# A change to a kernel

A Trainium2 kernel in raw Bass. Each change is traced through the code before it is run; then its result is given, and at the end why.

## The inputs

From the reference program:

~~~python
kernel_name = 'mk_cond_resid_d2_seqx_r4_aac9f7'
~~~

The reference program's inputs, by name, type and shape:

~~~text
x: float32 [8, 512, 256]
cond_256: float32 [8, 64]
L0_cond_Wqkv: float32 [768, 256]
L0_cond_bqkv: float32 [768]
L0_cond_Wout: float32 [256, 256]
L0_cond_bout: float32 [256]
L0_cond_Wc1: float32 [256, 320]
L0_cond_bc1: float32 [256]
L0_cond_Wc2: float32 [16, 256]
L0_cond_bc2: float32 [16]
L0_cond_We1: float32 [256, 64]
L0_cond_be1: float32 [256]
L0_cond_We2: float32 [256, 256]
L0_cond_be2: float32 [256]
L0_cond_ln_g: float32 [256]
L0_cond_ln_b: float32 [256]
L1_cond_rms_w: float32 [256]
L1_cond_wg_W: float32 [256, 8]
L1_cond_wg_b: float32 [8]
L1_cond_gg_W: float32 [64, 8]
L1_cond_gg_b: float32 [8]
L1_cond_W1: float32 [8, 256, 512]
L1_cond_b1: float32 [8, 512]
L1_cond_W2: float32 [8, 512, 512]
L1_cond_b2: float32 [8, 512]
L1_cond_W3: float32 [8, 512, 256]
L1_cond_b3: float32 [8, 256]
~~~

## The kernel

This version passes the check below. Parts that the changes do not touch are left out, as marked.

~~~python
import math
from contextlib import ExitStack
import numpy as np
import concourse.bass as bass
from concourse import mybir
P = 128
B, S, E = 8, 512, 256
H, HD = 16, 16
CD = 64
NX, M = 8, 512
T = B * S
ET = E // P
TT = S // P
G = 4
NG = H // G
HW = 32
SUM = HD
# ... lines 18 to 29 left out
TS = 256
TILES_MAX = 2 * T // TS + NX - 1
CAP = T + TS
ROW = E + 16
VW = E + HD
CW, DEST = E, E + NX
PADS = (S + TS) // P
WEIGHTS = (ET + M // P) * M + M // P * E
LAYERS = {"w1": (0, M), "w2": (ET * M, M), "w3": ((ET + M // P) * M, E)}
HALF = WEIGHTS // 2
QUARTER = WEIGHTS // 4
WSCALE = 16.0
MT = M // P
SUB = TS // P
# ... lines 44 to 50 left out
I32 = mybir.dt.int32
# ... lines 52 to 66 left out
PACKS = {
    "small": ("bq", "bk", "be1", "bc1", "rms_w", "boc", "wg", "gate_b", "bc2", "wc2", "ident", "count", "dest", "tri", "upto",
              "b1", "b2"),
    "cond": ("cT", "we1", "wc1c", "gg"),
    "norm": ("be2", "ln_g", "ln_b"),
    "coh": ("wc1x", "wv"),
    "field": ("woT", "we2"),
}
def packed():
    inside = {n for names in PACKS.values() for n in names}
    shapes = {n: s for n, s in SHAPES.items() if n not in inside}
    for name, names in PACKS.items():
        shapes[name] = [SHAPES[names[0]][0], sum(math.prod(SHAPES[n][1:]) for n in names)]
# ... lines 80 to 87 stand in the diff
        def sb(name, shape, dt=F32):
            return ctx.enter_context(nc.sbuf_tensor(name, shape, dt))
        banks = [ctx.enter_context(nc.psum_tensor(f"bank{i}", [P, 512], F32)) for i in range(8)]
        xs = nc.dram_tensor("xs", [NX * CAP + TS, ROW], F32).ap()
        parts_dram = nc.dram_tensor("parts_dram", [2, 2 * E, S], F16).ap()
        model(nc, ctx, dram, sb, banks, xs, parts_dram, out)
def shaped(flat, shape):
    names = "abcd"[:len(shape) - 1]
    sizes = dict(zip(names[1:], shape[2:]))
    return flat if len(names) == 1 else flat.rearrange(f"p ({' '.join(names)}) -> p {' '.join(names)}", **sizes)
def carve(flat, at, shape):
    size = int(np.prod(shape[1:]))
    return shaped(flat[0:shape[0], at:at + size], shape)
def after(engine, semaphore, count):
    if not (isinstance(count, int) and count == 0):
        engine.wait_ge(semaphore, count)
SHIFTS_AT = {14: (0, 1), 2: (1, 0), 6: (2, 0), 10: (3, 0)}
PLAN = {
# ... lines 106 to 116 left out
    11: [("at", 0, 0)],
    12: [("pj", 1, 2), ("count", 0, -1)],
    13: [("ot", 2, 0), ("pj", 3, 2)],
# ... lines 120 to 126 stand in the diff
LEAD = 6
FIRST, LAST = -28, B * SLOTS
FINAL = (B - 1) * SLOTS
# ... lines 130 to 134 left out
PROJECTIONS = (0, 2, 1, 3)
# ... lines 136 to 153 left out
    order = [t for s in range(FIRST, LAST) for t in shift_task(s) + tasks(s)]
# ... lines 155 to 163 left out
def model(nc, ctx, dram, sb, banks, xs, parts_dram, out):
    def sem(name):
        return ctx.enter_context(nc.semaphore(name))
    arena = sb("arena", [P, NX, 2, WEIGHTS], F16)
    def room(first, last):
        return arena[:, first:last, :, :].rearrange("p r c n -> p (r c n)")
    raw = sb("raw", [P, 2, HALF])
# ... lines 171 to 182 stand in the diff
    parts = carve(second, 0, [P, 2, 2 * ET, S])
    x_high, x_low = carve(second, 4 * ET * S, [P, 2, ET, S]), carve(second, 6 * ET * S, [P, 2, ET, S])
    q, k = (arena[:, 2:4, c, :].rearrange("p r (i n) -> p r i n", n=S) for c in range(2))
    pr = carve(room(4, 6).bitcast(F32), 0, [P, TT, G, S])
    sixth, seventh = room(6, 7).bitcast(F32), room(7, 8).bitcast(F32)
    v, att = carve(sixth, 0, [P, 2, TT, H + 1, SUM + 1]), carve(sixth, 2 * TT * (H + 1) * (SUM + 1), [P, TT, E])
    fv, attT = carve(seventh, 0, [P, TT, E]), carve(seventh, TT * E, [P, ET, S])
    xr = carve(seventh, TT * E + ET * S, [P, TT, E + NX])
    raw_words = raw[:, :, :].rearrange("p r n -> p (r n)")
    high, low, at = {}, {}, 0
# ... lines 193 to 196 left out
    lg = carve(raw_words, at // 2, [B, S])
    owned = [carve(raw_words, at // 2 + S, [P, EARLY, NX]), carve(raw_words, 0, [P, TILES_MAX + 2, 2 * NX])]
    product_of = [carve(raw_words, at // 2 + S + EARLY * NX, [P, EARLY, NX]),
                  carve(raw_words, 2 * NX * (TILES_MAX + 2), [P, TILES_MAX + 2, 2 * NX])]
    early = hh[0][:, :, :, :].rearrange("p r m n -> p (r m n)").bitcast(F32)
    crep = early[0:CD, :].rearrange("c (b p) -> c b p", p=P)
    vhalf = early[:, 0:2 * E].rearrange("p (t h d) -> p t h d", t=2, d=HD)
# ... lines 204 to 225 stand in the diff
            at += math.prod(SHAPES[n][1:])
    wgr = sb("wgr", [P, ET, NX])
    gbias = sb("gbias", [P, B, NX])
    cbias = sb("cbias", [P, ET, B])
    e1 = sb("e1", [P, ET, B])
    fpT = sb("fpT", [P, ET, B])
    st = sb("st", [B, 8])
    fa = sb("fa", [P, TT, B])
# ... lines 234 to 237 left out
    coh = sb("coh", [P, 2, TT, H])
# ... lines 239 to 247 left out
        sb(n, [P, TT]) for n in ("best_logit", "total", "inverse", "first_key", "second_key"))
# ... lines 249 to 253 left out
    NO = TILES_MAX + 2
    icount = sb("icount", [P, NX], I32)
# ... lines 256 to 258 left out
    order = sb("order", [P, NX], I32)
    used, number, wide = sb("used", [P, NO]), sb("number", [P, NO]), sb("wide", [P, NO])
    tables = [{n: sb(f"{n}{c}", [P, size], I32) for n in ("expert", "rank", "row")} for c, size in enumerate((EARLY, NO))]
    def entry(name, i):
# ... lines 263 to 269 stand in the diff
    fp_set = sem("fp_set")
    x_hi, x_lo = sem("x_hi"), sem("x_lo")
    parts_high, parts_done = sem("parts_high"), sem("parts_done")
    parts_out, stack_in = sem("parts_out"), sem("stack_in")
    lower_out, lower_in = sem("lower_out"), sem("lower_in")
    a_ready, a_read, b_ready, b_read = sem("a_ready"), sem("a_read"), sem("b_ready"), sem("b_read")
    mx_split, shift_in = sem("mx_split"), sem("shift_in")
    slots_free, out_copied = sem("slots_free"), sem("out_copied")
    misc_ready, misc_read = [sem("ready0"), sem("ready1")], [sem("read0"), sem("read1")]
    z_ready, ez_ready, coh_set = sem("z_ready"), sem("ez_ready"), sem("coh_set")
    fv_set, faded, xr_ready = sem("fv_set"), sem("faded"), sem("xr_ready")
    gates_kept = sem("gates_kept")
    squares, logit_link, logits_set, gate_exp = sem("squares"), sem("logit_link"), sem("logits_set"), sem("gate_exp")
    best_set, hot_set, row_link, picked_set = sem("best_set"), sem("hot_set"), sem("row_link"), sem("picked_set")
    v_set, vhalf_set, vpart_set = sem("v_set"), sem("vhalf_set"), sem("vpart_set")
    marked, placed, scattered = sem("marked"), sem("placed"), sem("scattered")
    slot_set = sem("slot_set")
    rows_kept, ends_set, filled = sem("rows_kept"), sem("ends_set"), sem("filled")
    link = sem("link")
    raw_in = [sem("raw_half0"), sem("raw_half1")]
    tile_in, tile_turned, tile_hi, tile_lo = sem("tile_in"), sem("tile_turned"), sem("tile_hi"), sem("tile_lo")
    made = [sem(f"layer{i}") for i in range(3)]
# ... lines 292 to 298 stand in the diff
    early_set, late_set = sem("early_set"), sem("late_set")
    a_bank, b_bank, pv_bank, misc = banks[0:3], banks[3:5], banks[5], banks[6:8]
    layer, t_bank, y_bank = [banks[1:3], banks[3:5]], banks[0], banks[5]
    bias = [w["b1"], w["b2"]]
    block = ctx.enter_context(nc.Block())
    def turns(engine, body):
# ... lines 305 to 307 left out
        with engine.Fori(0, (TILES_MAX - UNROLLED) // 2) as pair:
# ... lines 309 to 317 left out
        side, no = USES[t]
        engine.wait_ge(misc_read[side], no + 1)
    @block.sync
    def _(sp):
        def load(names, done):
            for n in names:
                sp.dma_start(w[n][tuple(slice(None) for _ in w[n].shape)], dram[n]).then_inc(done, 16)
        def load_x(b):
            sp.dma_start(xT[:, :, :], dram["xT"][:, :, b * S:(b + 1) * S]).then_inc(x_in, 16)
        def write_parts(n, b):
            i, done = PROJECTIONS[n], lower_out if b == 0 and n < 2 else parts_out
# ... lines 329 to 332 left out
            for c in range(2):
                sp.dma_start(parts_dram[c][i * P:(i + 1) * P, :], parts[:, c, i, :]).then_inc(done, 16)
# ... lines 335 to 345 left out
        def read_stack(b, j, pairs, done):
            for half in range(2):
                r = slice(half * ROW_HALF + j * HD, half * ROW_HALF + (j + 1) * HD)
                for stack, c, first in ((q, Q_PARTS[j], 0), (k, K_PARTS[j], E)):
                    here = parts_dram[c][first:first + E, :].rearrange("(i two d) n -> two d i n", two=2, d=HD)
                    sp.dma_start(stack[r, b % 2, pairs, :], here[half][:, pairs, :]).then_inc(done, 16)
# ... lines 352 to 451 left out
        for par in range(2):
# ... lines 453 to 457 left out
    def _(pool):
# ... lines 459 to 476 left out
        def field_values(b):
# ... lines 478 to 480 left out
            nc.gpsimd.tensor_tensor(fv[:, :, :], vsum[:, None, :].to_broadcast([P, TT, E]),
                                    fa[:, :, b:b + 1].to_broadcast([P, TT, E]), ALU.mult).then_inc(fv_set, 1)
        def bias_values(i, b):
            evicted(pool, ("v", i, b))
            pool.wait_ge(boc_set, 3)
            if i == 0 and b == 0:
                pool.wait_ge(third_in, 16 * len(THIRD_LOADS))
            here = v[:, b % 2, i, :, 0:HD]
            nc.gpsimd.tensor_tensor(here, here, bvx[:, :].rearrange("p (h d) -> p h d", d=HD), ALU.add).then_inc(v_set, 1)
        def sum_values(b):
# ... lines 491 to 495 left out
            nc.gpsimd.tensor_tensor(vpart[:, :].rearrange("p (h d) -> p h d", d=HD), vhalf[:, 0, :, :], vhalf[:, 1, :, :],
                                    ALU.add).then_inc(vpart_set, 1)
        def scale_logits(b):
            n = 3 * b
            pool.wait_ge(squares, TT * (b + 1))
            nc.gpsimd.tensor_scalar(ms[:, :], ssq[:, :], 1.0 / E, 1e-6, ALU.mult, ALU.add).then_inc(logit_link, 1)
# ... lines 502 to 508 left out
            nc.gpsimd.tensor_tensor(logit[:, :, :], logit[:, :, :], gbias[:, b:b + 1, :].to_broadcast([P, TT, NX]),
                                    ALU.add).then_inc(logits_set, 1)
        def lower_logits(b):
            pool.wait_ge(best_set, b + 1)
            nc.gpsimd.tensor_tensor(logit[:, :, :], logit[:, :, :], best_logit[:, :, None].to_broadcast([P, TT, NX]),
                                    ALU.subtract).then_inc(logits_set, 1)
        def mark(b):
            pool.wait_ge(hot_set, b + 1)
            nc.gpsimd.tensor_tensor(both[:, :, :], hot[:, 0, :, :], hot[:, 1, :, :], ALU.add).then_inc(marked, 1)
# ... lines 518 to 528 left out
        def keep_gate_inputs(b):
            pool.wait_ge(xr_in, 16 * (b + 1))
            pool.wait_ge(third_in, 16 * len(THIRD_LOADS))
            pool.wait_ge(v_set, TT * (b + 1))
            nc.gpsimd.tensor_copy(xr[:, :, E:E + NX], v[:, b % 2, :, H, 0:NX]).then_inc(gates_kept, 1)
        def add_out_bias(i):
            nc.gpsimd.tensor_tensor(xr[:, i, 0:E], xr[:, i, 0:E], w["bo"][:, :], ALU.add).then_inc(xr_ready, 1)
# ... lines 536 to 539 left out
            pool.wait_ge(row_link, 2 * b + 2)
        def scatter(first, last):
            for n in range(first, last):
# ... lines 543 to 559 stand in the diff
        nc.gpsimd.memset(ssq[:, :], 0.0).then_inc(cleared, 1)
        nc.gpsimd.memset(ones16[:, :], 1.0).then_inc(cleared, 1)
        nc.gpsimd.memset(power[:, :], -0.5).then_inc(cleared, 1)
        nc.gpsimd.memset(bvx[:, E + NX:VW], 0.0).then_inc(cleared, 1)
        nc.gpsimd.memset(high["wv"][:, :, E + NX:VW], 0.0).then_inc(cleared, 1)
        nc.gpsimd.memset(low["wv"][:, :, E + NX:VW], 0.0).then_inc(cleared, 1)
        pool.wait_ge(second_in, 16 * len(SECOND_LOADS))
# ... lines 567 to 569 left out
        for s in range(FIRST, LAST):
            b, at = s // SLOTS, s % SLOTS
            if at == 1 and 0 <= b < B:
                evicted(pool, ("coh", 0, b))
                nc.gpsimd.tensor_scalar(z[:, :, :], z[:, :, :], -88.0, None, ALU.max).then_inc(z_ready, 1)
            if at == 2:
                if 0 <= b - 1 < B:
                    fade(1, b - 1)
                if 0 <= b < B:
                    pool.wait_ge(ez_ready, b + 1)
                    nc.gpsimd.tensor_scalar(coh[:, b % 2, :, :], ez[:, :, :], 1e-8 / KEEP, (1.0 + 1e-8) / KEEP,
                                            ALU.mult, ALU.add).then_inc(coh_set, 1)
# ... lines 582 to 588 stand in the diff
            if at == 8:
                if 0 <= b - 1 < B:
                    scale_logits(b - 1)
                if 0 <= b < B:
# ... lines 593 to 619 left out
        take_hidden(0, 0, 0)
        def body(i, par, nth):
            now = i if isinstance(i, int) else None
            take_hidden(0, i + 1, 1 - par)
            if now == 1:
# ... lines 625 to 637 stand in the diff
                mark(B - 1)
            elif now == 7:
                weigh_rows(B - 1)
# ... lines 641 to 646 left out
            elif now == 10:
                scatter(4, 6)
            elif now == 11:
# ... lines 650 to 657 stand in the diff
        def a_tile(s, n):
            h = s // TT % NG * G + head_of(n, True)
            at, par, no = s % TT, s // SLOTS % 2, s * G + n
# ... lines 661 to 666 left out
            r = slice(h % 2 * ROW_HALF, h % 2 * ROW_HALF + STACK)
            nc.tensor.matmul(a_bank[no % A_RING][:, :], q[r, par, h // 2, at * P:(at + 1) * P], k[r, par, h // 2, :],
                             start=True, stop=True).then_inc(a_ready, 1)
        def b_tile(s, n):
            h = s // TT % NG * G + n
            at, par, no = s % TT, s // SLOTS % 2, s * G + n
# ... lines 673 to 679 left out
        def pv(s):
            g, jt, par = s // TT % NG, s % TT, s // SLOTS % 2
# ... lines 682 to 684 left out
            if s % SLOTS == 0:
                pe.wait_ge(cleared, 11)
                pe.wait_ge(bank_cleared, 1)
                pe.wait_ge(v_set, TT * (s // SLOTS + 1))
            for h in range(G):
                last = nc.tensor.matmul(pv_bank[HW * h:HW * h + SUM + 1, :], v[:, par, jt, g * G + h, :], pr[:, jt, h, :],
                                        start=(jt == 0), stop=(jt == TT - 1), tile_position=(0, HW * h))
            last.then_inc(slots_free, 1)
        def inputs_ready(t):
            what, i, b = t
            if what in ("pj", "c1", "v"):
                pe.wait_ge(x_lo, b + 1)
# ... lines 697 to 699 left out
            if what in ("pj", "c1", "v"):
                pe.wait_ge(w_low, 1 + SPLIT.index("wc1x" if what == "c1" else "wv" if what == "v" else
                                                  "wq" if i < ET else "wk"))
# ... lines 703 to 711 stand in the diff
            elif what == "field":
                evicted(pe, ("fpT", 0, 0))
                pe.wait_ge(third_in, 16 * len(THIRD_LOADS))
            elif what == "fa":
                pe.wait_ge(field_set, 1)
            elif what == "coh":
                evicted(pe, ("c1", 0, b))
                evicted(pe, ("c1", 1, b))
                pe.wait_ge(third_in, 16 * len(THIRD_LOADS))
# ... lines 721 to 729 left out
            elif what == "op":
# ... lines 731 to 733 left out
                pe.wait_ge(third_in, 16 * len(THIRD_LOADS))
# ... lines 735 to 737 left out
        def thirds(out_ap, wh, wl, xh, xl, first, last, swap):
            for n, (wp, xp) in enumerate(((wh, xh), (wl, xh), (wh, xl))):
                a, c = (xp, wp) if swap else (wp, xp)
                done = nc.tensor.matmul(out_ap, a, c, start=(first and n == 0), stop=(last and n == 2),
                                        skip_group_check=True)
            return done
        def turned(m, src):
            for t in range(TT):
                last = nc.tensor.transpose(m[:, t * P:(t + 1) * P], src(t), w["ident"][:, :])
            return last
        def product(t):
# ... lines 749 to 753 left out
            if what in ("pj", "c1"):
                n = "wc1x" if what == "c1" else "wq" if i < ET else "wk"
                f = slice(i % ET * P, (i % ET + 1) * P)
                for e in range(ET):
                    last = thirds(m[:, :], high[n][:, e, f], low[n][:, e, f], x_high[:, b % 2, e, :], x_low[:, b % 2, e, :],
                                  e == 0, e == ET - 1, False)
            elif what == "v":
                r = slice(i * P, (i + 1) * P)
                for e in range(ET):
                    last = thirds(m[:, 0:VW], high["wv"][:, e, :], low["wv"][:, e, :], x_high[:, b % 2, e, r],
                                  x_low[:, b % 2, e, r], e == 0, e == ET - 1, True)
            elif what == "cond":
                for f in range(ET):
                    nc.tensor.matmul(m[:, f * B:(f + 1) * B], w["we1"][:, f * P:(f + 1) * P], w["cT"][:, :],
                                     start=(f == 0), stop=True, skip_group_check=True)
                    last = nc.tensor.matmul(m[:, (ET + f) * B:(ET + f + 1) * B], w["wc1c"][:, f * P:(f + 1) * P],
                                            w["cT"][:, :], start=False, stop=True, skip_group_check=True)
            elif what == "wog":
# ... lines 772 to 775 left out
                for e in range(ET):
                    last = nc.tensor.matmul(m[:, ET * NX:(ET + 1) * NX], bocr[:, e, :], wgr[:, e, :],
                                            start=False, stop=(e == ET - 1), skip_group_check=True)
            elif what == "gg":
                for c in range(B):
                    last = nc.tensor.matmul(m[:, c * NX:(c + 1) * NX], crep[:, c, :], w["gg"][:, :],
                                            start=(c == 0), stop=True, skip_group_check=True)
            elif what == "fp":
                for e in range(ET):
                    last = nc.tensor.matmul(m[0:B, 0:E], e1[:, e, :], w["we2"][:, e, :], start=(e == 0), stop=(e == ET - 1))
            elif what == "fpT":
                for e in range(ET):
                    last = nc.tensor.transpose(m[:, e * B:(e + 1) * B], fp[:, e * P:(e + 1) * P], w["ident"][0:B, 0:B])
            elif what == "field":
                for e in range(ET):
                    last = nc.tensor.matmul(m[0:B, :], fpT[:, e, :], w["pe"][:, e, :], start=(e == 0), stop=(e == ET - 1))
            elif what == "fa":
                for t2 in range(TT):
                    last = nc.tensor.transpose(m[:, t2 * B:(t2 + 1) * B], lg[:, t2 * P:(t2 + 1) * P], w["ident"][0:B, 0:B])
            elif what == "coh":
                for t2 in range(TT):
                    for e in range(ET):
                        last = nc.tensor.matmul(m[:, t2 * H:(t2 + 1) * H], hT[:, e, t2 * P:(t2 + 1) * P],
                                                w["wc2"][:, e, :], start=(t2 == 0 and e == 0), stop=(e == ET - 1),
                                                skip_group_check=True)
            elif what == "vs":
                last = nc.tensor.matmul(m[:, 0:E], ones[:, :], vpart[:, :], start=True, stop=True)
            elif what == "mt":
                turned_shift = m[0:G, 0:S // 2].bitcast(F16)
                for t2 in range(TT):
                    last = nc.tensor.transpose(turned_shift[:, t2 * P:(t2 + 1) * P], mxp[:, i % 2, t2, :], ident[:, :])
            elif what == "ot":
                last = turned(m, lambda t2: oT[:, t2 * P:(t2 + 1) * P])
            elif what == "at":
                last = turned(m, lambda t2: att[:, t2, i * P:(i + 1) * P])
            elif what == "op":
                for e in range(ET):
                    last = nc.tensor.matmul(m[:, 0:E + NX], attT[:, e, i * P:(i + 1) * P], wox[:, e, :],
                                            start=(e == 0), stop=(e == ET - 1))
            elif what == "count":
                marks = both[:, :, :].rearrange("p t e -> p (t e)")
                nc.tensor.matmul(m[:, 0:TT * NX], tri16[:, :], marks, start=True, stop=True, skip_group_check=True)
                for t2 in range(1, TT + 1):
                    last = nc.tensor.matmul(m[:, t2 * NX:(TT + 1) * NX], ones16[:, :], marks[:, 0:(TT + 1 - t2) * NX],
                                            start=False, stop=(t2 == TT), skip_group_check=True)
            last.then_inc(misc_ready[side], 1)
        def turn(i):
            pe.wait_ge(tile_in, (i + 1) * 16)
            after(pe, tile_lo, i)
            for e in range(ET):
                for s in range(SUB):
                    last = nc.tensor.transpose(t_bank[:, (e * SUB + s) * P:(e * SUB + s + 1) * P],
                                               x_tile[:, s, e * P:(e + 1) * P], w["ident"][:, :])
            last.then_inc(tile_turned, 1)
        def weights(name, part, e, k, cols):
            first, width = LAYERS[name]
            at = first + k * width + cols.start
            return arena[:, bass.ds(e, 1), part, at:at + cols.stop - cols.start].rearrange("p a n -> p (a n)")
        def hidden(which, i, par, e):
# ... lines 835 to 839 left out
            for m in range(MT):
                if m % 2 == 0 and not (isinstance(i, int) and i == 0):
                    pe.wait_ge(full_set[which], (i - 1) * MT + m + 2)
                out = layer[which][m // 2][:, m % 2 * TS:(m % 2 + 1) * TS]
                c = slice(m * P, (m + 1) * P)
                for k in range(K):
                    if which == 1 and m == 0:
                        pe.wait_ge(lo[0], i * MT + k + 1)
                    ah, al = (xh[:, k, :], xl[:, k, :]) if which == 0 else (hh[0][:, par, k, :], hl[0][:, par, k, :])
                    for n, (a, part) in enumerate(((ah, 0), (ah, 1), (al, 0))):
                        last = nc.tensor.matmul(out, weights(name, part, e, k, c), a,
                                                start=(k == 0 and n == 0),
                                                stop=(k == K - 1 and n == 2), skip_group_check=True)
                last.then_inc(made[which], 1)
        def final(i, par, e):
            after(pe, y_made, i)
            for s in range(SUB):
                r = slice(s * P, (s + 1) * P)
                for k in range(MT):
                    if s == 0:
                        pe.wait_ge(lo[1], i * MT + k + 1)
                    ah, al = hh[1][:, par, k, r], hl[1][:, par, k, r]
                    for n, (a, part) in enumerate(((ah, 0), (ah, 1), (al, 0))):
                        last = nc.tensor.matmul(y_bank[:, s * E:(s + 1) * E], a,
# ... lines 864 to 866 left out
            last.then_inc(made[2], 1)
# ... lines 868 to 892 left out
        def body(i, par, nth):
            now = i if isinstance(i, int) else None
            next_rank = rank_of(i + 1)
            if now is not None and i + 1 < NX:
# ... lines 897 to 903 stand in the diff
            if now == 1:
# ... lines 905 to 911 stand in the diff
        final(TILES_MAX - 1, (TILES_MAX - 1) % 2, rank_of(TILES_MAX - 1))
    @block.scalar
    def _(act):
# ... lines 915 to 918 left out
        def split_weights(n):
            act.wait_ge(*((first_in, 16 * len(FIRST_LOADS)) if n in FIRST_LOADS else (third_in, 16 * len(THIRD_LOADS))))
            nc.scalar.activation(high[n][:, :, 0:E], w[n][:, :, :], ACT.Copy, scale=PSCALE).then_inc(w_high, 1)
        def split_x(b):
# ... lines 923 to 926 left out
            nc.scalar.activation(x_high[:, b % 2, :, :], xT[:, :, :], ACT.Copy).then_inc(x_hi, 1)
        def take(t):
            what, i, b = t
            if what == "pj":
                m, done = ready(t)
                if b == 0:
                    act.wait_ge(second_in, 16 * len(SECOND_LOADS))
                after(act, parts_done, 4 * b)
                nc.scalar.activation(full[:, i, :], m[:, :], ACT.Identity, scale=1.0 / PSCALE,
                                     bias=w["bq" if i < ET else "bk"][:, i % ET:i % ET + 1]).then_inc(done, 1)
            elif what == "c1":
                m, done = ready(t)
                nc.scalar.activation(hT[:, i, :], m[:, :], ACT.Tanh, scale=1.0 / PSCALE,
                                     bias=cbias[:, i, b:b + 1]).then_inc(done, 1)
            elif what == "v":
                m, done = ready(t)
# ... lines 943 to 945 left out
                nc.scalar.activation(v[:, b % 2, i, :, 0:HD], m[:, 0:VW].rearrange("p (h d) -> p h d", d=HD), ACT.Copy,
                                     scale=1.0 / PSCALE).then_inc(done, 1)
            elif what == "at":
                m, done = ready(t)
                nc.scalar.activation(attT[:, i, :], m[:, :], ACT.Copy).then_inc(done, 1)
            elif what == "cond":
                m, done = ready(t)
                for f in range(ET):
                    nc.scalar.activation(e1[:, f, :], m[:, f * B:(f + 1) * B], ACT.Relu, bias=w["be1"][:, f:f + 1])
                for f in range(ET):
                    last = nc.scalar.activation(cbias[:, f, :], m[:, (ET + f) * B:(ET + f + 1) * B], ACT.Identity,
                                                bias=w["bc1"][:, f:f + 1])
                last.then_inc(done, 1)
            elif what == "field":
                m, done = ready(t)
                act.wait_ge(max_set, 1)
                nc.scalar.activation(lg[:, :], m[0:B, :], ACT.Exp, bias=st[:, 5:6], accum_out=st[:, 6:7]).then_inc(done, 1)
        def copy_out(s):
# ... lines 964 to 968 left out
            nc.scalar.activation(oT[:, :], pv_bank[:, :], ACT.Copy).then_inc(out_copied, 1)
# ... lines 970 to 979 left out
        def weigh(b):
            act.wait_ge(logits_set, 2 * b + 2)
            nc.scalar.activation(gate[:, :, :], logit[:, :, :], ACT.Exp).then_inc(gate_exp, 1)
        def split_quarter(rank, c):
            act.wait_ge(raw_in[c // 2], 16 * (rank + 1))
            if (rank, c) == (0, 0):
                act.wait_ge(parts_out, written_before(B))
                act.wait_ge(x_lo, B)
# ... lines 988 to 990 left out
            nc.scalar.activation(arena[:, rank, 0, c * QUARTER:(c + 1) * QUARTER], raw_quarter(c), ACT.Copy, scale=WSCALE)\
                .then_inc(split_hi, 1)
        def take_turned(i):
            act.wait_ge(tile_turned, i + 1)
            after(act, made[0], i * MT)
            nc.scalar.activation(xh[:, :, :].rearrange("p e n -> p (e n)"), t_bank[:, :], ACT.Copy).then_inc(tile_hi, 1)
        def take_hidden(which, i, par, splits=None):
# ... lines 998 to 1015 stand in the diff
                split_weights("wc1x")
                split_weights("wv")
            if scored(s):
# ... lines 1019 to 1023 left out
            if at == 10 and 0 <= b - 1 < B:
                weigh(b - 1)
# ... lines 1026 to 1037 left out
            elif s == FINAL + 15:
                take_hidden(0, 0, 0)
# ... lines 1040 to 1043 left out
        def body(i, par, nth):
            r, now = split_rank(i), i if isinstance(i, int) else None
            take_hidden(0, i + 1, 1 - par, r)
            take_turned(i + 2)
            if now == 2:
                take(("at", 1, B - 1))
# ... lines 1050 to 1058 stand in the diff
        V = nc.vector
        n_link = [0]
        def chain(ins):
# ... lines 1062 to 1079 left out
        def take(t):
            what, i, b = t
            side, no = USES[t]
            m, done = misc[side], misc_read[side]
# ... lines 1084 to 1086 left out
            if what == "wog":
                V.tensor_copy(wox[:, :, E:E + NX], m[:, 0:ET * NX].rearrange("p (f e) -> p f e", f=ET))
                V.tensor_copy(bvx[:, E:E + NX], m[:, ET * NX:(ET + 1) * NX]).then_inc(done, 1)
                dve.wait_ge(done, no + 1)
                V.memset(sq[:, 1:2], 0.0).then_inc(boc_set, 1)
            elif what == "gg":
# ... lines 1093 to 1095 left out
                V.tensor_tensor(gb, gb, w["gate_b"][:, 1:2, :].to_broadcast([P, B, NX]), ALU.add).then_inc(done, 1)
                dve.wait_ge(done, no + 1)
            elif what == "fp":
                chain(V.tensor_tensor(fp[:, :], m[0:B, 0:E], w["be2"][:, :], ALU.add))
                chain(V.reduce_sum(st[:, 0:1], fp[:, :], axis=X))
                V.tensor_scalar(st[:, 1:2], st[:, 0:1], 1.0 / E, None, ALU.mult).then_inc(done, 1)
                dve.wait_ge(done, no + 1)
# ... lines 1103 to 1110 left out
                V.tensor_tensor(fp[:, :], fp[:, :], w["ln_b"][:, :], ALU.add).then_inc(fp_set, 1)
            elif what == "fpT":
                V.tensor_copy(fpT[:, :, :], m[:, 0:ET * B].rearrange("p (k b) -> p k b", k=ET)).then_inc(done, 1)
            elif what == "field":
                V.tensor_reduce(st[:, 5:6], m[0:B, :], X, ALU.max, negate=True).then_inc(max_set, 1)
                dve.wait_ge(done, no + 1)
# ... lines 1117 to 1198 left out
        def early_table(step):
# ... lines 1200 to 1228 left out
            elif step == 6:
# ... lines 1230 to 1232 left out
                V.scalar_tensor_tensor(tables[0]["row"][:, :], w["count"][:, 0:n], float(TS), number[:, 0:n],
                                       ALU.mult, ALU.subtract).then_inc(early_set, 1)
        def late_table(step):
# ... lines 1236 to 1256 left out
            elif step == 4:
# ... lines 1258 to 1260 left out
                chain(V.scalar_tensor_tensor(number[:, :], number[:, :], float(-NX * CAP), used[:, :], ALU.add, ALU.mult))
                V.tensor_scalar(tables[1]["row"][:, :], number[:, :], float(NX * CAP), None, ALU.add).then_inc(late_set, 1)
        def split_weights(n):
            dve.wait_ge(w_high, SPLIT.index(n) + 1)
            V.scalar_tensor_tensor(low[n][:, :, 0:E], w[n][:, :, :], PSCALE, high[n][:, :, 0:E], ALU.mult, ALU.subtract)\
                .then_inc(w_low, 1)
        def take_turned(i):
            dve.wait_ge(tile_hi, i + 1)
            nc.vector.tensor_tensor(xl[:, :, :].rearrange("p e n -> p (e n)"), t_bank[:, :],
                                    xh[:, :, :].rearrange("p e n -> p (e n)"), ALU.subtract).then_inc(tile_lo, 1)
        def take_hidden(which, i, par, splits=None):
            for m in range(MT):
# ... lines 1273 to 1295 stand in the diff
            elif (rank, c) == (1, 0):
                side, no = USES["c1", 1, B - 1]
                dve.wait_ge(misc_ready[side], no + 1)
# ... lines 1299 to 1304 left out
            elif (rank, c) == (6, 0):
                evicted_at = USES["at", 1, B - 1]
                dve.wait_ge(misc_ready[evicted_at[0]], evicted_at[1] + 1)
# ... lines 1308 to 1318 stand in the diff
        for f in range(ET):
            chain(V.tensor_scalar(wgr[:, f, :], w["wg"][:, f, :], w["rms_w"][:, f:f + 1], None, ALU.mult))
        V.memset(sq[:, 0:1], 0.0).then_inc(wgr_set, 1)
        V.tensor_scalar(high["wv"][:, :, E:E + NX], wgr[:, :, :], PSCALE, None, ALU.mult).then_inc(wg_set, 1)
# ... lines 1323 to 1329 stand in the diff
            b, at = s // SLOTS, s % SLOTS
            if s == -18:
                split_weights("wc1x")
                split_weights("wv")
# ... lines 1334 to 1400 left out
def kernel(**inputs):
# ... lines 1402 to 1405 left out
    dram = {}
    for n, shape in INPUTS.items():
        assert list(arrays[n].shape) == shape, n
        dram[n] = nc.dram_tensor("in_" + n, shape, F32, kind="ExternalInput").ap()
# ... lines 1410 to 1463 left out
~~~

## The check

Each version is built for the chip and then run in the instruction-level simulator with its race detector on. The run must end, and the outputs must be finite and agree with the reference within bounds. A version can fail by a data race, a semaphore race, a deadlock, NaN or inf, wrong values, a read of memory that it has not written, or a refusal by the build. The simulator fills memory that was never written with NaN and refuses most reads of bytes that still belong to an earlier tile.

## Change 1, to the kernel above

~~~diff
--- before.py
+++ after.py
@@ -80,8 +80,9 @@
     return shapes
 INPUTS = packed()
 FIRST_LOADS = ("wq", "wk")
-SECOND_LOADS = ("small", "cond", "field", "norm")
+SECOND_LOADS = ("small", "cond")
 THIRD_LOADS = ("coh", "pe", "wo", "bv", "bo")
+FOURTH_LOADS = ("field", "norm")
 SPLIT = ("wq", "wk", "wc1x", "wv")
 def program(nc, dram, out):
     with ExitStack() as ctx:
@@ -120,7 +121,7 @@
     14: [],
     15: [("c1", 1, 1)],
 }
-SETUP_PLAN = {-27: ["cond"], -18: ["wog"], -17: ["fp"], -12: ["fpT", "gg"], -11: ["field"], -9: ["fa"]}
+SETUP_PLAN = {-27: ["cond"], -18: ["wog"], -17: ["fp"], 1: ["fpT"], 2: ["gg"], 3: ["field"], 5: ["fa"]}
 ROUTE_AT = {(9, 0): 0, (10, 1): 1, (11, 0): 2, (11, 1): 3, (12, 0): 4, (13, 1): 5}
 SLOTS = NG * TT
 BIAS_AT = {14: 14, 15: 15, 0: 16, 1: 17}
@@ -171,12 +172,12 @@
     x_tile = sb("x_tile", [P, SUB, E])
     x_parts = sb("x_parts", [P, 2, ET, TS], F16)
     xh, xl = x_parts[:, 0, :, :], x_parts[:, 1, :, :]
-    hf = [sb(f"hf{i}", [P, 2, MT, TS]) for i in range(2)]
+    hf = [sb(f"hf{i}", [P, MT, TS]) for i in range(2)]
     hh = [sb(f"hh{i}", [P, 2, MT, TS], F16) for i in range(2)]
     hl = [sb(f"hl{i}", [P, 2, MT, TS], F16) for i in range(2)]
-    y = sb("y", [P, SUB, E])
+    y = sb("y", [P, 2, SUB, E])
     tag = sb("tile_tag", [P, 2, SUB, ROW - E])
-    y_dest = sb("y_dest", [P, SUB], I32)
+    y_dest = sb("y_dest", [P, 2, SUB], I32)
     b3 = sb("w_b3", INPUTS["b3"])
     first, second = room(0, 1).bitcast(F32), room(1, 2)
     xT, full, hT = carve(first, 0, [P, ET, S]), carve(first, ET * S, [P, 2 * ET, S]), carve(first, 3 * ET * S, [P, ET, S])
@@ -204,22 +205,22 @@
     vpart = early[:, 2 * E:3 * E]
     x_words = x_parts[:, :, :, :].rearrange("p c e n -> p (c e n)").bitcast(F32)
     ones, z, ez = carve(x_words, E, [P, P]), carve(x_words, E + P, [P, TT, H]), carve(x_words, E + P + TT * H, [P, TT, H])
-    y_words = y[:, :, :].rearrange("p s e -> p (s e)")
+    y_words = y[:, :, :, :].rearrange("p r s e -> p (r s e)")
     fp, sq = carve(y_words, 0, [B, E]), carve(y_words, E, [B, E])
     b3_words = b3[:, :, :].rearrange("p x e -> p (x e)")
     oT, vsum, bvx = carve(b3_words, 0, [P, S]), carve(b3_words, S, [P, E]), carve(b3_words, S + E, [P, VW])
     shift = carve(b3_words[:, S + E + VW:S + E + VW + S].bitcast(F16), 0, [G, 2, S])
-    hf_words = [a[:, :, :, :].rearrange("p r m n -> p (r m n)") for a in hf]
+    pr_words = room(4, 6).bitcast(F32)
     hh_words = hh[1][:, :, :, :].rearrange("p r m n -> p (r m n)").bitcast(F32)
     bocr = carve(hh_words, 3 * E, [P, ET, P])
     wox = sb("wox", [P, ET, E + NX])
-    hl_words = hl[0][:, :, :, :].rearrange("p r m n -> p (r m n)").bitcast(F32)
+    hl_words = [a[:, :, :, :].rearrange("p r m n -> p (r m n)").bitcast(F32) for a in hl]
     small = sb("small", INPUTS["small"])
     w = {n: carve(region_, at, SHAPES[n]) for region_, at, n in (
-        (hf_words[0], 0, "wq"), (hf_words[0], ET * E, "wk"), (hf_words[1], 0, "pe"), (x_words, 0, "bo"))}
+        (pr_words, 0, "wq"), (pr_words, ET * E, "wk"), (hl_words[1], 0, "pe"), (x_words, 0, "bo"))}
     w.update(wo=wox[:, :, 0:E], bv=bvx[:, 0:E], b3=b3)
-    for name, words, at in (("small", small, 0), ("cond", hl_words, 0), ("norm", hh_words, 0),
-                            ("coh", hf_words[0], 2 * ET * E), ("field", hf_words[1], ET * S)):
+    for name, words, at in (("small", small, 0), ("cond", hl_words[0], 0), ("norm", hh_words, 0),
+                            ("coh", pr_words, 2 * ET * E), ("field", pr_words, 4 * ET * E)):
         w[name] = carve(words, at, INPUTS[name])
         for n in PACKS[name]:
             w[n] = carve(words, at, SHAPES[n])
@@ -263,7 +264,7 @@
         late = not isinstance(i, int) or i >= EARLY
         return tables[late][name][0:1, bass.ds(i, 1)]
     x_in, xr_in = sem("x_in"), sem("xr_in")
-    first_in, second_in, third_in = sem("first_in"), sem("second_in"), sem("third_in")
+    first_in, second_in, third_in, fourth_in = (sem(n + "_in") for n in ("first", "second", "third", "fourth"))
     w_high, w_low, wg_set, wgr_set, boc_set = sem("w_high"), sem("w_low"), sem("wg_set"), sem("wgr_set"), sem("boc_set")
     cleared, ones_set, bank_cleared = sem("cleared"), sem("ones_set"), sem("bank_cleared")
     max_set, field_exp, field_set = sem("max_set"), sem("field_exp"), sem("field_set")
@@ -292,7 +293,7 @@
     full_set = [sem(f"full{i}") for i in range(2)]
     hi = [sem(f"hi{i}") for i in range(2)]
     lo = [sem(f"lo{i}") for i in range(2)]
-    y_made, y_done, y_out = sem("y_made"), sem("y_done"), sem("y_out")
+    y_made, y_done, y_out = sem("y_made"), sem("y_done"), [sem("y_out0"), sem("y_out1")]
     tag_in = [sem(f"tag_in{i}") for i in range(2)]
     b3_in = sem("b3_in")
     split_hi, split_lo = sem("split_hi"), sem("split_lo")
@@ -543,17 +544,18 @@
                 i, t = divmod(n, TT)
                 pool.indirect_dma_start(out=xs, out_offset=bass.IndirectOffsetOnAxis(ap=slot[:, i, t:t + 1], axis=0),
                                         in_=rows[:, t, :], in_offset=None).then_inc(scattered, 16)
-        def take_hidden(which, i, par):
+        def take_hidden(which, i, par, nth=None):
             for m in range(MT):
                 pool.wait_ge(hi[which], i * MT + m + 1)
-                nc.gpsimd.tensor_tensor(hl[which][:, par, m, :], hf[which][:, par, m, :], hh[which][:, par, m, :],
+                nc.gpsimd.tensor_tensor(hl[which][:, par, m, :], hf[which][:, m, :], hh[which][:, par, m, :],
                                         ALU.subtract).then_inc(lo[which], 1)
                 if which == 1 and m == MT - 2 and not (isinstance(i, int) and i == 0):
                     pool.wait_ge(y_done, i)
-        def scatter_result():
+                    after(pool, y_out[par], (nth - 1) * 16 * SUB)
+        def scatter_result(par):
             for s in range(SUB):
-                pool.indirect_dma_start(out=out, out_offset=bass.IndirectOffsetOnAxis(ap=y_dest[:, s:s + 1], axis=0),
-                                        in_=y[:, s, :], in_offset=None, compute_op=ALU.add).then_inc(y_out, 16)
+                pool.indirect_dma_start(out=out, out_offset=bass.IndirectOffsetOnAxis(ap=y_dest[:, par, s:s + 1], axis=0),
+                                        in_=y[:, par, s, :], in_offset=None, compute_op=ALU.add).then_inc(y_out[par], 16)
         nc.gpsimd.memset(ones[:, :], 1.0).then_inc(cleared, 1)
         nc.gpsimd.memset(v[:, :, :, 0:H, SUM:SUM + 1], 1.0).then_inc(cleared, 1)
         nc.gpsimd.memset(rows[:, :, :], 0.0).then_inc(cleared, 1)
@@ -582,7 +584,7 @@
             for t in tasks(s - 1):
                 if t[0] == "v":
                     bias_values(t[1], t[2])
-            if at == 5 and 0 <= b + 2 < B:
+            if at == 5 and 0 < b + 2 < B:
                 split_x(b + 2)
             if at == 6 and 0 <= b < B:
                 sum_values(b)
@@ -625,13 +627,13 @@
                 fade(1, B - 1)
             elif now == 5:
                 lower_logits(B - 1)
-            take_hidden(1, i, par)
+            take_hidden(1, i, par, nth)
             if now == 1:
                 pool.wait_ge(rows_kept, 16 * (SNAPSHOT + 1))
             elif now == UNROLLED - 1:
                 pool.wait_ge(rows_kept, 16 * B)
             if now != 0:
-                scatter_result()
+                scatter_result(1 - par)
             if now == 4:
                 scale_logits(B - 1)
             elif now == 6:
@@ -650,8 +652,10 @@
                 scatter(6, 8)
         turns(pool, body)
         pool.wait_ge(y_done, TILES_MAX)
-        scatter_result()
-        pool.wait_ge(y_out, 16 * SUB * TILES_MAX)
+        pool.wait_ge(y_out[TILES_MAX % 2], 16 * SUB * (TILES_MAX // 2))
+        scatter_result((TILES_MAX - 1) % 2)
+        for par in range(2):
+            pool.wait_ge(y_out[par], 16 * SUB * ((TILES_MAX + 1 - par) // 2))
         pool.wait_ge(scattered, 16 * 2 * TT * B)
     @block.tensor
     def _(pe):
@@ -703,9 +707,11 @@
             elif what == "cond":
                 pe.wait_ge(second_in, 16 * len(SECOND_LOADS))
             elif what in ("wog", "gg"):
+                pe.wait_ge(fourth_in, 16 * len(FOURTH_LOADS))
                 pe.wait_ge(boc_set, 2)
                 pe.wait_ge(wgr_set, 1)
             elif what == "fp":
+                pe.wait_ge(fourth_in, 16 * len(FOURTH_LOADS))
                 evicted(pe, ("cond", 0, 0))
             elif what == "fpT":
                 pe.wait_ge(fp_set, 1)
@@ -897,7 +903,7 @@
                 pe.wait_ge(split_lo, 4 * (i + 2))
             hidden(0, i + 1, 1 - par, next_rank)
             turn(i + 2)
-            if now in (0, 3, 7):
+            if now in (0, 3):
                 for t in tail_tasks(now):
                     product(t)
             hidden(1, i, par, rank_of(i))
@@ -905,7 +911,7 @@
                 pe.wait_ge(out_copied, B * NG)
             if now != 0:
                 final(i - 1, 1 - par, rank_of(i - 1))
-            if now in (1, 2):
+            if now in (1, 2, 7):
                 for t in tail_tasks(now):
                     product(t)
         turns(pe, body)
@@ -998,18 +1004,21 @@
             e = act.value_load(entry("expert", i), min_val=0, max_val=NX - 1)
             for m in range(MT):
                 act.wait_ge(made[which], i * MT + m // 2 * 2 + 2)
-                if not (isinstance(i, int) and i < 2):
-                    act.wait_ge(lo[which], (i - 1) * MT)
-                nc.scalar.activation(hf[which][:, par, m, :], layer[which][m // 2][:, m % 2 * TS:(m % 2 + 1) * TS],
+                if not (isinstance(i, int) and i < 1):
+                    act.wait_ge(lo[which], (i - 1) * MT + m + 1)
+                nc.scalar.activation(hf[which][:, m, :], layer[which][m // 2][:, m % 2 * TS:(m % 2 + 1) * TS],
                                      ACT.Relu, bias=bias[which][:, bass.ds(e, 1), m], scale=1.0 / WSCALE)\
                     .then_inc(full_set[which], 1)
                 if splits is not None and m % 2 == 1:
                     split_quarter(splits, m // 2 + 2 * which)
-        for n in SECOND_LOADS:
-            act.dma_start(w[n][tuple(slice(None) for _ in w[n].shape)], dram[n]).then_inc(second_in, 16)
+        def load(names, done):
+            for n in names:
+                act.dma_start(w[n][tuple(slice(None) for _ in w[n].shape)], dram[n]).then_inc(done, 16)
+        load(SECOND_LOADS, second_in)
         split_x(0)
         split_weights("wq")
         split_weights("wk")
+        load(FOURTH_LOADS, fourth_in)
         for s in range(FIRST, LAST):
             b, at = s // SLOTS, s % SLOTS
             if s == -18:
@@ -1050,9 +1059,9 @@
             if now == 4:
                 for t in range(TT):
                     square_rows(t, B - 1)
+            elif now == 6:
+                weigh(B - 1)
             take_hidden(1, i, par, r)
-            if now == 5:
-                weigh(B - 1)
         turns(act, body)
     @block.vector
     def _(dve):
@@ -1273,23 +1282,23 @@
                 dve.wait_ge(full_set[which], i * MT + m + 1)
                 if m == 0 and not (isinstance(i, int) and i < 2):
                     dve.wait_ge(made[which + 1], (i - 1) * (MT if which == 0 else 1))
-                nc.vector.tensor_copy(hh[which][:, par, m, :], hf[which][:, par, m, :]).then_inc(hi[which], 1)
+                nc.vector.tensor_copy(hh[which][:, par, m, :], hf[which][:, m, :]).then_inc(hi[which], 1)
                 if splits is not None and m % 2 == 1:
                     split_quarter(splits, m // 2 + 2 * which)
         def take_final(i, par, nth):
             e = dve.value_load(entry("expert", i), min_val=0, max_val=NX - 1)
             dve.wait_ge(made[2], i + 1)
-            after(dve, y_out, i * 16 * SUB)
+            after(dve, y_out[par], (nth - 1) * 16 * SUB)
             for s in range(SUB):
-                last = nc.vector.scalar_tensor_tensor(y[:, s, :], y_bank[:, s * E:(s + 1) * E], 1.0 / WSCALE,
+                last = nc.vector.scalar_tensor_tensor(y[:, par, s, :], y_bank[:, s * E:(s + 1) * E], 1.0 / WSCALE,
                                                       w["b3"][:, bass.ds(e, 1), :].rearrange("p a n -> p (a n)"),
                                                       ALU.mult, ALU.add)
             last.then_inc(y_made, 1)
             dve.wait_ge(tag_in[par], 16 * nth)
             dve.wait_ge(y_made, i + 1)
             for s in range(SUB):
-                nc.vector.tensor_scalar(y[:, s, :], y[:, s, :], tag[:, par, s, bass.ds(e, 1)], None, ALU.mult)
-            nc.vector.tensor_copy(y_dest[:, :], tag[:, par, :, DEST - E]).then_inc(y_done, 1)
+                nc.vector.tensor_scalar(y[:, par, s, :], y[:, par, s, :], tag[:, par, s, bass.ds(e, 1)], None, ALU.mult)
+            nc.vector.tensor_copy(y_dest[:, par, :], tag[:, par, :, DEST - E]).then_inc(y_done, 1)
         def split_quarter(rank, c):
             if (rank, c) == (0, 0):
                 dve.wait_ge(parts_done, 4 * B)
@@ -1308,11 +1317,15 @@
             dve.wait_ge(split_hi, 4 * rank + c + 1)
             hi_part, lo_part = (arena[:, rank, n, c * QUARTER:(c + 1) * QUARTER] for n in range(2))
             V.scalar_tensor_tensor(lo_part, raw_quarter(c), WSCALE, hi_part, ALU.mult, ALU.subtract).then_inc(split_lo, 1)
-        V.memset(pv_bank[:, :], 0.0).then_inc(bank_cleared, 1)
-        for half in range(2):
+        def set_units(half):
             r = slice(half * ROW_HALF + HW, (half + 1) * ROW_HALF)
             V.memset(k[r, :, :, :].bitcast(F32), UNIT_PAIR).then_inc(ones_set, 1)
+        V.memset(pv_bank[:, :], 0.0).then_inc(bank_cleared, 1)
+        set_units(0)
+        dve.wait_ge(x_hi, 1)
+        V.tensor_tensor(x_low[:, 0, :, :], xT[:, :, :], x_high[:, 0, :, :], ALU.subtract).then_inc(x_lo, 1)
         split_weights("wq")
+        split_weights("wk")
         dve.wait_ge(second_in, 16 * len(SECOND_LOADS))
         V.tensor_copy(crep[:, :, :], w["cT"][:, :, None].to_broadcast([CD, B, P])).then_inc(boc_set, 1)
         V.tensor_copy(bocr[:, :, :], w["boc"][:, :, None].to_broadcast([P, ET, P])).then_inc(boc_set, 1)
@@ -1323,7 +1336,7 @@
         dve.wait_ge(wg_set, 1)
         V.scalar_tensor_tensor(low["wv"][:, :, E:E + NX], wgr[:, :, :], PSCALE, high["wv"][:, :, E:E + NX],
                                ALU.mult, ALU.subtract).then_inc(wg_set, 1)
-        split_weights("wk")
+        set_units(1)
         dve.wait_ge(cleared, 11)
         chain(V.tensor_copy(start[:, :], region[:, :]))
         for s in range(FIRST, LAST):
~~~

### Trace

1. The diff in order.
- Load groups: `field` and `norm` move to `FOURTH_LOADS`, with semaphore `fourth_in`.
- `SETUP_PLAN`: `fpT`, `gg`, `field`, `fa` move to s = 1, 2, 3, 5.
- Buffers: `hf` loses its parity axis; `y` and `y_dest` gain one.
- Staging: `wq`, `wk`, `coh`, `field` go to `pr_words`, and `pe` goes to `hl_words[1]`.
- `y_out` becomes two semaphores.
- Pool: x split of batch 0 dropped; result scatter by parity; new tail waits.
- PE: waits on `fourth_in`; tail tasks of turn 7 move after `final`.
- Act: `lo` wait changed, loads split, `weigh` moved.
- DVE: single `hf`, parity `y`, x split of batch 0, `set_units` split, `wk` split earlier.

2. Space and carve bounds. `WEIGHTS` = 6·512 + 4·256 = 4096, so `room(4, 6)` has 8192 fp32 words. `wq` takes 0..512, `wk` 512..1024, `coh` 1024..2048, `field` 2048..3072. `pe` is 2·512 = 1024 words, exactly one `hl` buffer of 2·4·256 halves. The two `hf` shrink by 8192 bytes each and `y` grows by 2048 bytes. No overflow.

3. Can the softmax writes to `pr` overtake readers of the staged weights? `pr` results depend on `a_ready`, and the q/k stacks depend on projections behind `w_low`. `wog` at -18 and `fp` at -17 are the printed setup users of `woT` and `we2`, and PE matmuls complete in program order, as the Trainium skill's TensorE page states. `wv` and `wc1x` are split at s = -18, and PE waits on the matching `w_low` before those products. The exact first `pr` write is left out; the printed dependencies put it after these products.

4. Who waits for the fourth loads? `wog`, `gg` and `fp` wait for 32 on `fourth_in`. DVE reads `be2`, `ln_g`, `ln_b` only in take `fp`, after PE's product is ready, so its order follows through PE. `fpT` waits `fp_set`. The `cond` pack and `small` stay in `second_in`, now 32. `norm` occupies words 0..768 of hh[1] and `bocr` 768..1024, so they are disjoint.

5. Batch 0 of x. Pool's old split was at s = -27 (b = -2, at = 5), and `0 < b + 2` drops only that one. DVE waits `x_hi` >= 1, writes `x_low[:, 0]`, increments `x_lo`. Could Pool's increment for batch 1 satisfy a wait for 1? Batch 1 reuses the single `xT`, so its load has to follow batch 0's reader. That load's wait is left out, but it concerns the same count as before. The split order wq, wk, wc1x, wv matches `SPLIT`.

6. Moved `gg`: is `crep` still intact at s = 2? `crep` covers all 1024 words of hh[0] on 64 partitions, and `vhalf` and `vpart` use words 0..768. Pool calls `sum_values` for b = 0 at s = 6, after slot 2 in plan. Before the change, the `v_set` count for batch 0 came after `gg` on PE; now `pv` at s = 0 requires all four v tiles, so `v_set` >= 4 precedes `gg`. That order is gone.

7. Another order for step 6: Pool at s = 5 runs `split_x(2)`, which needs Act's third `x_hi`. Act's queue is in order, and its scores follow PE's `b_ready`. If Act splits batch 2 after scoring slots beyond 2, `gg` has completed. The slot of that Act call and lines 491-495 are left out, so this remains the weakest order, though with four slots between the two accesses.

8. Field chain: `field` at 3 waits eviction of `fpT` (slot 1); DVE sets `max_set`, Act does Exp, and `fa` at 5 waits `field_set`. The `vs` sums follow slot 6, so `fa` is available before field values of batch 0. Cross waits DVE to Act and back occur within one task, with DVE incrementing `max_set` first. `lg` lies in `raw`, which the expert weights enter only in the last batch.

9. Single `hf`, tile i, chunk m: Act waits `lo` >= (i-1)·4 + m + 1. Tile 0: no wait. Tile 1, m = 0: 1. Tile 38, m = 3: 152. Pool's `lo` comes after `hi`, so both readers are done. Cycle? Act `take_hidden(0, i+1)` needs `lo[0]` of tile i, made by Pool in body i-1. Act `take_hidden(1, i)` needs `lo[1]` of i-1, also Pool body i-1, whose `y_done` wait concerns tile i-2. PE's `final(i-2)` sits in body i-1. No cycle closes.

10. Result scatter. Tile i-1 is issued in body i after `y_done` >= i and `y_out[par]` >= (nth-1)·32. With nth the 1-based count of a parity, as `tag_in[par], 16 * nth` uses it, i = 2 gives 32 (tile 0 landed) before tile 1 is scattered. i = 1 needs nothing. i = 20 gives 320, tiles 0..18. Accumulating scatters are therefore serial, which the Trainium skill's DMA page requires for the same bytes. How `turns` forms nth is left out.

11. End: `TILES_MAX` = 32 + 7 = 39. The wait `y_out[1]` >= 32·19 covers tiles 1..37. Tile 38 goes out on parity 0. Final waits are 32·20 and 32·19, exact counts. DVE rewriting `y[par]` waits for tile i-2's scatter; `y_dest` follows it.

12. Tail moves. `weigh(B-1)` at turn 6 follows Pool's `lower_logits` of turn 5; Act reaches it without DVE finishing body 6, since tile 7 of layer 0 needs `lo[0]` of tile 6 and `made[0]` of tile 7, which do not wait for that body. `count` at turn 7 follows `final(6)`, which needs `y_made` >= 6 and `lo[1]` of tile 6, both available from body 6. Pool's `mark` is at turn 6. This closes on the printed order.

13. `set_units(1)` now follows the weight splits. It still writes before the main DVE loop, with the total `ones_set` = 2, so only lateness changes.

14. Forecast. No certain fault appears. The riskiest access is the `vhalf` write over `crep` after `gg` at s = 2, ordered by Pool's slot-5 wait on `x_hi` behind Act's scores. The accumulate order closes on `after(pool, y_out[par], (nth - 1) * 16 * SUB)`. A pass is expected, with a data race as the alternative.

Verdict before the run: it passes the check (chance of passing: 69 in 100).

### Result

The version passed the check. It also gave the right result on a Trainium2 chip.

## Why change 1 passed

A near version failed with a data race:

~~~text
RaceCondition: Single-core race (core 0)
READ(out) without proper synchronization with prior op WRITE(out) that updates y_out0 to 16, but this READ only waited on y_out0 >= 0. Both are SDMA packets (numbered per (queue, engine) ring, over the whole run, in the order their producers registered them): prior is packet #56 on SWDGE queue 0 (qPoolDynamic) engine 0; current is packet #58 on SWDGE queue 0 (qPoolDynamic) engine 0: same ring (engine 0), but no packet from #56 up to (not including) #58 carries DMB, and a bit on the later packet itself orders nothing before it. Remedy: DMB on the earlier packet (or one between them) if the prod [cut]
[cut]
~~~

From that version to this one:

~~~diff
--- before.py
+++ after.py
@@ -545,5 +545,5 @@
                 pool.indirect_dma_start(out=xs, out_offset=bass.IndirectOffsetOnAxis(ap=slot[:, i, t:t + 1], axis=0),
                                         in_=rows[:, t, :], in_offset=None).then_inc(scattered, 16)
-        def take_hidden(which, i, par):
+        def take_hidden(which, i, par, nth=None):
             for m in range(MT):
                 pool.wait_ge(hi[which], i * MT + m + 1)
@@ -552,4 +552,5 @@
                 if which == 1 and m == MT - 2 and not (isinstance(i, int) and i == 0):
                     pool.wait_ge(y_done, i)
+                    after(pool, y_out[par], (nth - 1) * 16 * SUB)
         def scatter_result(par):
             for s in range(SUB):
@@ -627,5 +628,5 @@
             elif now == 5:
                 lower_logits(B - 1)
-            take_hidden(1, i, par)
+            take_hidden(1, i, par, nth)
             if now == 1:
                 pool.wait_ge(rows_kept, 16 * (SNAPSHOT + 1))
@@ -652,4 +653,5 @@
         turns(pool, body)
         pool.wait_ge(y_done, TILES_MAX)
+        pool.wait_ge(y_out[TILES_MAX % 2], 16 * SUB * (TILES_MAX // 2))
         scatter_result((TILES_MAX - 1) % 2)
         for par in range(2):
~~~

The easiest place to break was the order between accumulating scatters into `out`. `y` and `y_out` were split by parity, and DVE's `after(dve, y_out[par], (nth - 1) * 16 * SUB)` guards only the reuse of the same half, that is tile i-2. It no longer orders tile i-1's scatter behind tile i-2's.

The near version had only that. In body 2, Pool waited `y_done` >= 2, and DVE's wait for tile 1 was on `y_out[1]` with count 0. Tile 1's scatter could therefore read `out` while tile 0's write was open. The message says so: the prior write takes y_out0 to 16, and the read waited on y_out0 >= 0. The write that takes y_out0 to 16 is tile 0's first scatter; tile 1 is the likely reader, since the message names the read only by its packet.

The added Pool line `after(pool, y_out[par], (nth - 1) * 16 * SUB)` gives y_out[0] >= 32 in body 2, before `scatter_result(1 - par)` sends tile 1. Body 3 waits for y_out[1] >= 32. After the loop, `pool.wait_ge(y_out[TILES_MAX % 2], 16 * SUB * (TILES_MAX // 2))` asks 608 on y_out[1] before tile 38.

The rule comes from the message and from the Trainium skill's DMA page: an accumulate reads its destination and writes it later, and the same ring does not hold a later read behind that write. The near version on the chip: not run.

The trace in hindsight. The forecast was right. Step 10 decided it, with step 11 for the last tile; step 14 nevertheless ranked the `crep` overlap as riskiest. Step 2 is false: "The two `hf` shrink by 8192 bytes each". Each goes from 2·4·256·4 = 8192 to 4096 bytes, so 4096 each and 8192 together. Step 10 is false in "Accumulating scatters are therefore serial": tiles are ordered, but the two scatters of one tile (`SUB` = 2) have no wait between them. Steps 3, 5, 7 and 10 lean on left-out lines: the first `pr` write, the x load's wait, Act's split slot with the `vhalf` lines, and how `turns` forms nth. The pass settles those doubts for the simulator; the chip's right result shows no harm in that run.

To carry over. When a buffer and its completion semaphore are split by parity, check that accumulating DMAs into the shared destination still wait for the other parity's last transfer, including after the loop, and not only for reuse of their own half.
